# A change to a kernel

A Trainium2 kernel in raw Bass. Each change is traced through the code before it is run; then its result is given, and at the end why.

## The inputs

From the reference program:

~~~python
kernel_name = 'mk_early_fusion_d1_tok_img1024_r4_8d2848'
~~~

The reference program's inputs, by name, type and shape:

~~~text
x: float32 [16, 3, 96, 96]
txt: float32 [16, 128, 256]
L0_tok_W: float32 [768, 256]
L0_tok_b: float32 [256]
L0_tok_cls_token: float32 [1, 1, 256]
L0_attn_W_qkv: float32 [768, 256]
L0_attn_W_o: float32 [256, 256]
L0_ffn_router_w: float32 [256, 8]
L0_ffn_w1: float32 [8, 256, 1024]
L0_ffn_b1: float32 [8, 1024]
L0_ffn_w2: float32 [8, 1024, 256]
L0_ffn_b2: float32 [8, 256]
L0_ffn_gamma: float32 [8, 256]
L0_ffn_beta: float32 [8, 256]
~~~

## The kernel

This version passes the check below. Parts that the changes do not touch are left out, as marked.

~~~python
from contextlib import ExitStack
import numpy as np
import concourse.bass as bass
from concourse import mybir
F32 = mybir.dt.float32
F16 = mybir.dt.float16
BF16 = mybir.dt.bfloat16
I32 = mybir.dt.int32
U32 = mybir.dt.uint32
ALU = mybir.AluOpType
ACT = mybir.ActivationFunctionType
AX = mybir.AxisListType
P = 128
NB, CH, IMG, PATCH = 16, 3, 96, 16
GRID = IMG // PATCH
NPATCH = GRID * GRID
KP = CH * PATCH * PATCH // P
D = 256
KD = D // P
TXT = 128
S = 1 + NPATCH + TXT
SR = S + 1
TAIL = S - P
HEAD = 1 + NPATCH
NH, DK = 16, 16
PAIRS = NH // 2
E, FF = 8, 1024
KF = FF // P
N = NB * S
# ... lines 30 to 33 left out
WSCALE = 64.0
VSCALE = 8.0
# ... lines 36 to 42 left out
def wait_apart(eng, sem, value, stood):
    if not isinstance(value, int):
        value = eng.to_reg(value)
    eng.wait_ge(stood, 1)
    eng.wait_ge(sem, value)
# ... lines 48 to 50 left out
    def __call__(self, ins, alone=False):
# ... lines 52 to 57 left out
def stage_attention(nc, a, wts):
    W1H, W1L, W2H, W2L = wts
    with ExitStack() as ctx:
        sb = lambda n, s, d: ctx.enter_context(nc.sbuf_tensor(n, s, d))
        ps = lambda n, s, d=F32: ctx.enter_context(nc.psum_tensor(n, s, d))
        sem = lambda n: ctx.enter_context(nc.semaphore(n))
        ident = sb("ident", [P, P], F32)
        ident_h = sb("ident_h", [P, P], F16)
        ident_b = sb("ident_b", [P, P], BF16)
        mask_m = sb("mask_m", [P, P], BF16)
        mask_t = sb("mask_t", [P, S], BF16)
        cosT = sb("cosT", [P, 2, DK], F32)
        sinT = sb("sinT", [P, 2, DK], F32)
# ... lines 71 to 73 left out
        wq_h = sb("wq_h", [P, KD, 3 * D], F16)
        wq_l = sb("wq_l", [P, KD, 3 * D], F16)
        wo_h = sb("wo_h", [P, KD, D], F16)
        wo_l = sb("wo_l", [P, KD, D], F16)
        rw = sb("rw", [P, KD, E], F32)
# ... lines 79 to 83 left out
        ve1 = sb("ve1", [P, 2, 1], F32)
        rs1 = sb("rs1", [P, 2, 1], F32)
        xh = sb("xh", [P, KD, 2 * P], F16)
        xl = sb("xl", [P, KD, 2 * P], F16)
        rt1 = sb("rt1", [P, 2, 2 * D], F32)
# ... lines 89 to 96 stand in the diff
        mx_t = sb("mx_t", [P, 8], F32)
        mT_m = sb("mT_m", [2 * PAIRS, P], F16)
# ... lines 99 to 115 stand in the diff
        ve2 = sb("ve2", [P, 2, 1], F32)
        rs2 = sb("rs2", [P, 2, 1], F32)
        XR = sb("XR", [P, 2, 2, XROW], F32)
        lg = sb("lg", [P, 2, E], F32)
        m8 = sb("m8", [P, 2, 8], F32)
# ... lines 121 to 135 left out
        small = PT[:, :, :, :].rearrange("p a j t -> p (a j t)")
        wq32 = small[:, 0:3 * D * KD].rearrange("p (k f) -> p k f", k=KD)
        wo32 = small[:, 3 * D * KD:4 * D * KD].rearrange("p (k f) -> p k f", k=KD)
# ... lines 139 to 146 left out
        A6 = ps("A6", [P, 512])
        A7 = ps("A7", [P, 512])
        AQ = ps("AQ", [P, 2, 512])
        AS = [ps("AS0", [P, 512]), ps("AS1", [P, 512])]
        AT = [ps("AT0", [P, 512]), ps("AT1", [P, 512])]
# ... lines 152 to 159 stand in the diff
        block = ctx.enter_context(nc.Block())
        def await_(eng, name, value):
            if isinstance(value, int) and value <= 0:
                return
            eng.wait_ge(s[name], value)
        def there(b):
            return not isinstance(b, int) or 0 <= b < NB
# ... lines 167 to 177 left out
        def _(sp):
# ... lines 179 to 185 left out
            def load_rows(dst, b, landed):
# ... lines 187 to 189 left out
                sp.dma_start(dst[0:TAIL, 1, :], txt[bass.ds(b * TXT + P - HEAD, TAIL), :]).then_inc(landed, 16)
# ... lines 191 to 196 left out
            def move_maxima(b, par):
                sp.wait_ge(s["mt_ok"], 2 * b + 2)
                rows = QA[48:113:64, par]
                sp.dma_start(rows[:, :, 0:P], mT_m[:, :]).then_inc(s["mrow"], 16)
                for c, (a0, n, gap) in zip((0, 6), TAIL_UNITS):
                    for g in range(2):
                        sp.dma_start(rows[:, a0 + g * gap:a0 + g * gap + n, P:S],
                                     mT_t[c:c + 2 * n, 64 * g:64 * g + TAIL]).then_inc(s["mrow"], 16)
            def store_h2(b):
                sp.wait_ge(s["h2_ok"], b + 1)
                sp.dma_start(a["h2_rows"][bass.ds(b * S, P), :], HR[:, 0, :]).then_inc(s["h2_out"], 16)
                sp.dma_start(a["h2_rows"][bass.ds(b * S + P, TAIL), :], HR[0:TAIL, 1, :]).then_inc(s["h2_out"], 16)
# ... lines 209 to 212 left out
            sp.wait_ge(s["cleared"], 1)
            load_rows(H, 0, s["h_in"])
            load_w1(0)
            def one(b, par):
                if there(b + 1):
                    await_(sp, "xn_ok", b + 1)
                    load_rows(H, b + 1, s["h_in"])
                if there(b) and there(b - 1):
                    await_(sp, "wlo", 2 * b)
# ... lines 222 to 224 left out
                if there(b - 2):
# ... lines 226 to 228 left out
                    await_(sp, "x2_ok", normed)
                    await_(sp, "h2_out", stored)
                    load_rows(HR, b - 2, s["hr_in"])
                if there(b):
                    await_(sp, "wlo", 2 * b + 1)
                    load_w2(b)
                if there(b - 1):
                    move_maxima(b - 1, 1 - par)
            rounds(sp, one)
            sp.wait_ge(s["h2_out"], 32 * NB)
        @block.gpsimd
# ... lines 240 to 248 stand in the diff
                nc.gpsimd.memset(consts[:, i:i + 1], v)
            nc.gpsimd.memset(blk[:, :, 0, :, 48:SLOT], 0.0)
            nc.gpsimd.memset(blk[:, :, 1, :, 48:49], MSCALE)
            nc.gpsimd.memset(blk[:, :, 1, :, 49:SLOT], 0.0).then_inc(s["cleared"], 1)
            pool.wait_ge(s["const_in"], 16 * (len(CONSTS) + 1))
            nc.gpsimd.tensor_copy(dest[:, :, :], route_c[:, 18:22].rearrange("p (a b) -> p a b", a=2)).then_inc(s["ready"], 1)
            pool.wait_ge(s["cleared"], 1)
# ... lines 256 to 258 left out
            def rope(b):
                pool.wait_ge(s["rt_ok"], 3 * b + 3)
                await_(pool, "hi_ok", 4 * b)
                nc.gpsimd.tensor_tensor(rt1[:, :, :], rt1[:, :, :], rt2[:, :, :], ALU.add).then_inc(s["rope_ok"], 1)
            def lows(b):
                pool.wait_ge(s["hi_ok"], 4 * b + 4)
                r = rt1[:, :, :].rearrange("p a (q h d) -> p a q h d", q=2, h=NH)
                for q, slot in ((0, 2), (1, 1)):
                    nc.gpsimd.tensor_tensor(blk[:, :, q, :, slot * DK:(slot + 1) * DK], r[:, :, q],
                                            blk[:, :, q, :, 0:DK], ALU.subtract).then_inc(s["lo_ok"], 1)
            def select(b, units):
                for u in units:
                    a0, n = ST_UNITS[u // 2]
                    wait_apart(pool, s["exp_ok"], 8 * b + u + 1, s["cleared"])
                    v = PT[:, u % 2, a0:a0 + n, 0:P]
                    nc.gpsimd.affine_select(out=v, in_=v, compare_op=ALU.is_ge, fill=0.0, base=0,
                                            pattern=[[0, n], [1, P]], channel_multiplier=-1).then_inc(s["sel_ok"], 1)
            def select_tail(b):
                wait_apart(pool, s["exp_ok"], 8 * b + 8, s["cleared"])
# ... lines 278 to 288 stand in the diff
                nc.gpsimd.tensor_tensor(e1[:, :, :], ed[:, :, :], consts[:, 0:1].rearrange("p (o a) -> p o a", o=1).to_broadcast([P, 2, 1]),
                                        ALU.add).then_inc(s["gate_step"], 1)
                pool.wait_ge(s["gate_step"], 4 * b + 1)
                nc.gpsimd.tensor_tensor(XR[:, :, 0, D:D + 1], e1[:, :, :],
                                        consts[:, 1:2].rearrange("p (o a) -> p o a", o=1).to_broadcast([P, 2, 1]),
                                        ALU.pow).then_inc(s["gate_step"], 1)
                pool.wait_ge(s["gate_step"], 4 * b + 2)
                nc.gpsimd.tensor_tensor(XR[:, :, 1, D:D + 1], XR[:, :, 0, D:D + 1], ed[:, :, :], ALU.mult).then_inc(s["gate_step"], 1)
                step = consts[:, 2:3].rearrange("p (o a) -> p o a", o=1).to_broadcast([P, 2, 2])
                nc.gpsimd.tensor_tensor(dest[:, :, :], dest[:, :, :], step, ALU.add).then_inc(s["gate_step"], 1)
                pool.wait_ge(s["gate_step"], 4 * b + 4)
                nc.gpsimd.tensor_tensor(XR[:, :, :, D + 1:D + 2].rearrange("p a c o -> p a (c o)"), dest[:, :, :],
                                        consts[:, 3:4].rearrange("p (o a) -> p o a", o=1).to_broadcast([P, 2, 2]), ALU.add).then_inc(s["row_ok"], 1)
            def scatter(b):
                wait_apart(pool, s["row_ok"], b + 1, s["cleared"])
                pool.wait_ge(s["x2b_ok"], b + 1)
                pool.wait_ge(s["slot_ok"], b + 1)
                for half, n in ((0, P), (1, TAIL)):
# ... lines 307 to 311 left out
            def one(b, par):
                if there(b + 1) and there(b):
                    rsqrt(ve1, rs1, "rs1_ok", "ve1_ok", b + 1)
                if there(b - 3):
                    rsqrt(ve2, rs2, "rs2_ok", "ve2_ok", b - 3)
                if there(b - 2):
                    select(b - 2, range(6))
# ... lines 319 to 326 stand in the diff
                    gates(b - 3)
                    scatter(b - 3)
            rounds(pool, one)
            pool.wait_ge(s["scattered"], 64 * NB)
        @block.scalar
        def _(act):
            act.dma_start(pw, a["tok_w"].rearrange("(k p) d -> p k d", p=P)).then_inc(s["tokw_in"], 16)
            act.dma_start(pb, a["tok_b"].rearrange("(a d) -> a d", a=1).to_broadcast([P, D])).then_inc(s["tokb_in"], 16)
# ... lines 335 to 337 left out
            nc.scalar.activation(wq_h[:, :, :], wq32, ACT.Copy, scale=WSCALE).then_inc(s["wcv"], 1)
            nc.scalar.activation(wo_h[:, :, :], wo32, ACT.Copy, scale=WSCALE).then_inc(s["wcv"], 1)
            act.wait_ge(s["cleared"], 1)
            act.wait_ge(s["wcv"], 4)
            def x_high(b):
                act.wait_ge(s["xT_ps"], b + 1)
                nc.scalar.activation(xh[:, :, :], A6[:, :].rearrange("p (k t) -> p k t", k=KD), ACT.Copy).then_inc(s["xh_ok"], 1)
# ... lines 345 to 352 stand in the diff
                r = rt1[:, :, :].rearrange("p a (q h d) -> p a q h d", q=2, h=NH)
                for q, slot in ((0, 0), (1, 0), (0, 1), (1, 2)):
                    nc.scalar.activation(blk[:, :, q, :, slot * DK:(slot + 1) * DK], r[:, :, q], ACT.Copy).then_inc(s["hi_ok"], 1)
            def qa_evac(b, par, q):
                for u in range(2):
                    act.wait_ge(s["qa_ps"], 4 * b + 2 * q + u + 1)
                    await_(act, "st_ps", 8 * (b - 1))
                    src = AQ[:, u, :].bitcast(F16)[:, 0:4 * SR].rearrange("p (j t) -> p j t", j=4)[:, :, 0:S]
                    nc.scalar.activation((QA, KA)[q][:, par, 4 * u:4 * u + 4, 0:S], src, ACT.Copy).then_inc(s["qa_ev"], 1)
            def exps(b):
                await_(act, "pv_ps", b)
                u = 0
                for a0, n in ST_UNITS:
                    for odd in range(2):
                        u += 1
                        act.wait_ge(s["st_ps"], 8 * b + u)
                        nc.scalar.activation(PT[:, odd, a0:a0 + n, :],
                                             AT[odd][:, 0:n * S].rearrange("p (j t) -> p j t", j=n),
                                             ACT.Exp, scale=DK ** -0.5).then_inc(s["exp_ok"], 1)
                for odd in range(2):
                    u += 1
                    act.wait_ge(s["st_ps"], 8 * b + u)
# ... lines 375 to 397 stand in the diff
            def logits_copy(b):
                act.wait_ge(s["lg_ps"], b + 1)
                nc.scalar.activation(lg[:, :, :], A7[:, 0:2 * E].rearrange("p (a e) -> p a e", a=2), ACT.Copy).then_inc(s["lgc_ok"], 1)
            def gate_exp(b):
                act.wait_ge(s["df_ok"], b + 1)
                nc.scalar.activation(ed[:, :, :], df[:, :, :], ACT.Exp).then_inc(s["ed_ok"], 1)
            def one(b, par):
# ... lines 405 to 412 left out
                if there(b - 1):
                    w_high(b - 1, 1)
                if there(b - 2):
                    exps(b - 2)
# ... lines 417 to 424 stand in the diff
                    logits_copy(b - 3)
                    gate_exp(b - 3)
                if there(b):
                    w_high(b, 0)
# ... lines 429 to 431 left out
        def _(dve):
            dve.wait_ge(s["wcv"], 2)
            nc.vector.scalar_tensor_tensor(out=wq_l[:, :, :], in0=wq32, scalar=WSCALE, in1=wq_h[:, :, :],
                                           op0=ALU.mult, op1=ALU.subtract).then_inc(s["wcv"], 1)
            nc.vector.scalar_tensor_tensor(out=wo_l[:, :, :], in0=wo32, scalar=WSCALE, in1=wo_h[:, :, :],
                                           op0=ALU.mult, op1=ALU.subtract).then_inc(s["wcv"], 1)
# ... lines 438 to 442 left out
            dve.wait_ge(s["cleared"], 1)
# ... lines 444 to 452 left out
            def normed(src, mv, rs, dst):
                for half in range(2):
                    ins = nc.vector.tensor_scalar(dst[:, half], src[:, half, :], mv[:, half, 0:1], rs[:, half, :],
                                                  ALU.subtract, ALU.mult)
                return ins
            def norm1_stats(b):
                link = Chain(dve, s["norm_step"], b * 2, s["cleared"])
                dve.wait_ge(s["h_in"], 64 * b + 64)
                stats(link, H, st1, mv1, ve1).then_inc(s["ve1_ok"], 1)
            def norm1_apply(b):
                await_(dve, "rope_ok", b)
                dve.wait_ge(s["rs1_ok"], b + 1)
                normed(H, mv1, rs1, xn).then_inc(s["xn_ok"], 1)
            def x_low(b):
                dve.wait_ge(s["xh_ok"], b + 1)
                nc.vector.tensor_tensor(xl[:, :, :], A6[:, :].rearrange("p (k t) -> p k t", k=KD), xh[:, :, :],
                                        ALU.subtract).then_inc(s["xl_ok"], 1)
            def rotate(b):
                dve.wait_ge(s["qk_ps"], 2 * b + 2)
                await_(dve, "lo_ok", 2 * b)
                def heads(v):
                    return v.rearrange("p a (h n two) -> p a h n two", h=2 * NH, two=2)
                def table(v, which):
                    v = v[:, :, :].rearrange("p a (o n two) -> p a o n two", o=1, two=2)[:, :, :, :, which]
                    return v.to_broadcast([P, 2, 2 * NH, DK // 2])
                cs = cosT[:, :, :].rearrange("p a (o n) -> p a o n", o=1).to_broadcast([P, 2, 2 * NH, DK])
                nc.vector.tensor_tensor(rt1[:, :, :].rearrange("p a (h n) -> p a h n", n=DK),
                                        AQ[:, :, :].rearrange("p a (h n) -> p a h n", n=DK), cs, ALU.mult).then_inc(s["rt_ok"], 1)
                for even in range(2):
                    nc.vector.tensor_tensor(heads(rt2[:, :, :])[:, :, :, :, even], heads(AQ[:, :, :])[:, :, :, :, 1 - even],
                                            table(sinT, even), ALU.mult).then_inc(s["rt_ok"], 1)
            def maxima(b):
                u = 0
                for r in range(2):
                    for odd in range(2):
                        u += 1
                        dve.wait_ge(s["s_ps"], 8 * b + u)
                        nc.vector.tensor_reduce(mx_m[:, odd, 4 * r:4 * r + 4],
                                                AS[odd][:, :].rearrange("p (j t) -> p j t", j=4), AX.X, ALU.max).then_inc(s["s_max"], 1)
                for c0, (a0, n, gap) in zip((0, 6), TAIL_UNITS):
                    for odd in range(2):
                        u += 1
# ... lines 495 to 508 stand in the diff
                nc.vector.tensor_scalar(mT_t[:, :], AS[0][0:8, P:2 * P], -1.0 / MSCALE, None, ALU.mult).then_inc(s["mt_ok"], 1)
            def w_low(b, which):
                dve.wait_ge(s["whi"], 2 * b + which + 1)
                n, high, low = ((1, W1H, W1L), (4, W2H, W2L))[which]
                nc.vector.scalar_tensor_tensor(out=low[:, bass.ds(b * n, n), :], in0=stg[:, :].rearrange("p (a f) -> p a f", a=n),
                                               scalar=WSCALE, in1=high[:, bass.ds(b * n, n), :],
                                               op0=ALU.mult, op1=ALU.subtract).then_inc(s["wlo"], 1)
# ... lines 516 to 534 stand in the diff
                nc.vector.scalar_tensor_tensor(out=HR[:, :, :], in0=A7[:, :].rearrange("p (a t) -> p a t", a=2),
                                               scalar=1.0 / WSCALE, in1=HR[:, :, :], op0=ALU.mult, op1=ALU.add).then_inc(s["h2_ok"], 1)
                dve.wait_ge(s["h2_ok"], b + 1)
                stats(link, HR, st2, mv2, ve2).then_inc(s["ve2_ok"], 1)
            def norm2_apply(b):
                await_(dve, "scattered", 64 * b)
                dve.wait_ge(s["rs2_ok"], b + 1)
                normed(HR, mv2, rs2, XR[:, :, 0, 0:D]).then_inc(s["x2_ok"], 1)
            def choose(b, link):
                wait_apart(dve, s["lgc_ok"], b + 1, s["cleared"])
# ... lines 545 to 550 left out
                nc.vector.tensor_tensor(df[:, :, :], m8[:, :, 1:2], m8[:, :, 0:1], ALU.subtract).then_inc(s["df_ok"], 1)
                link(nc.vector.tensor_tensor(idf[:, :, :], i8[:, :, 0:2],
                                             route_c[:, 16:18].rearrange("p (a o) -> p a o", o=1).to_broadcast([P, 2, 2]), ALU.add))
# ... lines 554 to 562 left out
            def place(b, link):
                dve.wait_ge(s["rk_ps"], b + 1)
                link(nc.vector.tensor_tensor(rkb[:, :, :], A7[:, 32:32 + 2 * E].rearrange("p (a e) -> p a e", a=2),
                                             route_c[:, 8:16].rearrange("p (o e) -> p o e", o=1).to_broadcast([P, 2, E]), ALU.add))
                for c in range(2):
                    ins = nc.vector.tensor_tensor(prod[:, :, c, :], onehot[:, :, c, :], rkb[:, :, :], ALU.mult)
# ... lines 569 to 573 left out
            def one(b, par):
                link = Chain(dve, s["route_step"], (b - 3) * RS, s["cleared"])
# ... lines 576 to 582 left out
                    norm1_stats(b + 1)
                if there(b - 3):
                    residual(b - 3, link)
                    norm2_apply(b - 3)
                if there(b):
# ... lines 588 to 595 stand in the diff
                    choose(b - 3, link)
                if there(b):
# ... lines 598 to 605 stand in the diff
                if there(b - 2):
                    o_norm(b - 2)
            rounds(dve, one)
            nc.vector.tensor_copy(a["total"][:, :], run[:, 0, :])
        @block.tensor
        def _(pe):
            mm = nc.tensor.matmul
            pe.wait_ge(s["tokw_in"], 16)
            for k in range(KP):
                pe.wait_ge(patch_in[k], 16)
                for t, (r0, n) in enumerate(tok_tiles):
                    ins = mm(acc[t][0:n, :], pt[:, k, r0:r0 + n], pw[:, k, :], start=(k == 0), stop=(k == KP - 1))
# ... lines 618 to 621 left out
            pe.wait_ge(s["cleared"], 1)
            def three(out, xh_, xl_, wh_, wl_, start, stop):
                mm(out, xh_, wh_, start=start, stop=False)
                mm(out, xh_, wl_, start=False, stop=False)
                return mm(out, xl_, wh_, start=False, stop=stop)
            def turn(dst, src, done):
                for k in range(KD):
                    for half in range(2):
                        ins = nc.tensor.transpose(dst[:, k * 2 * P + half * P:k * 2 * P + half * P + P],
                                                  src[:, half, k * P:(k + 1) * P], ident[:, :])
# ... lines 632 to 638 stand in the diff
                    pe.wait_ge(s["xl_ok"], b + 1)
                    await_(pe, "qa_ev", 4 * b)
                for k in range(KD):
                    t = slice(half * P, half * P + P)
                    ins = three(AQ[:, half, :], xh[:, k, t], xl[:, k, t], wq_h[:, k, 0:2 * D], wq_l[:, k, 0:2 * D],
                                k == 0, k == KD - 1)
                ins.then_inc(s["qk_ps"], 1)
            def project_v(b):
                for half in range(2):
                    for k in range(KD):
                        t = slice(half * P, half * P + P)
                        ins = three(A6[:, half * D:(half + 1) * D], xh[:, k, t], xl[:, k, t],
                                    wq_h[:, k, 2 * D:3 * D], wq_l[:, k, 2 * D:3 * D], k == 0, k == KD - 1)
                ins.then_inc(s["v_ps"], 1)
            def qa_turn(b, q):
                if q == 0:
                    pe.wait_ge(s["lo_ok"], 2 * b + 2)
                else:
                    pe.wait_ge(s["qa_ev"], 4 * b + 2)
                for u in (2 * q, 2 * q + 1):
                    j0 = 4 * (u % 2)
                    out = AQ[:, u % 2, :].bitcast(F16)
                    for j in range(4):
                        for half, n in ((0, P), (1, TAIL)):
                            src = blk[0:n, half, q, 2 * (j0 + j):2 * (j0 + j) + 2, :].rearrange("p h d -> p (h d)")
                            ins = nc.tensor.transpose(out[:, j * SR + half * P:j * SR + half * P + n], src, ident_h[0:n, 0:n])
                    ins.then_inc(s["qa_ps"], 1)
            def wait_bank(b, u):
                await_(pe, "s_max", 8 * b + (u - 2))
            def scores(b, par):
                pe.wait_ge(s["qa_ev"], 4 * b + 4)
                await_(pe, "mt_ok", 2 * b)
                u = 0
                for r in range(2):
                    for odd in range(2):
                        u += 1
                        wait_bank(b, u)
                        mm(AS[odd][:, :].rearrange("p (j t) -> p j t", j=4), ident_b[:, :],
                           mask_m[:, :].rearrange("p (j t) -> p j t", j=1).to_broadcast([P, 4, P]), start=True, stop=False,
                           skip_group_check=True)
                        rows = slice(64 * odd, 64 * odd + 64)
                        for j in range(4):
                            ins = mm(AS[odd][:, j * P:(j + 1) * P], QA[rows, par, 4 * r + j, 0:P], KA[rows, par, 4 * r + j, 0:P],
                                     start=False, stop=(j == 3), skip_group_check=True)
                        ins.then_inc(s["s_ps"], 1)
                for a0, n, gap in TAIL_UNITS:
                    for odd in range(2):
                        u += 1
                        wait_bank(b, u)
                        mm(AS[odd][:, 0:n * S].rearrange("p (j t) -> p j t", j=n), ident_b[:, :],
                           mask_t[:, :].rearrange("p (j t) -> p j t", j=1).to_broadcast([P, n, S]),
                           start=True, stop=False, skip_group_check=True)
                        rows = slice(64 * odd, 64 * odd + 64)
                        for g in range(2):
                            for j in range(n):
                                jj = a0 + g * gap + j
                                ins = mm(AS[odd][64 * g:64 * g + TAIL, j * S:(j + 1) * S], QA[rows, par, jj, P:S],
                                         KA[rows, par, jj, 0:S], start=False, stop=True, skip_group_check=True)
                        ins.then_inc(s["s_ps"], 1)
            def maxima_turn(b):
                pe.wait_ge(s["s_max"], 8 * b + 8)
                nc.tensor.transpose(AS[0][0:2 * PAIRS, 0:P], mx_m[:, :, :].rearrange("p a j -> p (a j)"), ident[:, :])
                nc.tensor.transpose(AS[0][0:8, P:2 * P], mx_t[:, :], ident[:, :]).then_inc(s["mt_ps"], 1)
            def scores_turned(b, par, units):
                for u in units:
                    odd = u % 2
                    rows = slice(64 * odd, 64 * odd + 64)
# ... lines 706 to 712 stand in the diff
                        for j in range(n):
                            ins = mm(AT[odd][:, j * S:(j + 1) * S], KA[rows, par, a0 + j, 0:P], QA[rows, par, a0 + j, 0:S],
                                     start=True, stop=True, skip_group_check=True)
                    else:
                        for j in range(PAIRS):
                            ins = mm(AT[odd][0:TAIL, j * TAIL:(j + 1) * TAIL], KA[rows, par, j, P:S], QA[rows, par, j, P:S],
# ... lines 719 to 751 stand in the diff
                        t = slice(half * P, half * P + P)
                        ins = three(A7[:, half * D:(half + 1) * D], oh[:, k, t], ol[:, k, t], wo_h[:, k, :], wo_l[:, k, :],
                                    k == 0, k == KD - 1)
                ins.then_inc(s["pj_ps"], 1)
            def x2_turn(b):
                pe.wait_ge(s["x2_ok"], b + 1)
                turn(A7, XR[:, :, 0, 0:D], "x2t_ps")
            def logits(b):
                pe.wait_ge(s["x2t_ok"], b + 1)
                for half in range(2):
                    for k in range(KD):
                        ins = mm(A7[:, half * E:(half + 1) * E], x2T[:, k, half * P:(half + 1) * P], rw[:, k, :],
                                 start=(k == 0), stop=(k == KD - 1))
                ins.then_inc(s["lg_ps"], 1)
            def ranks(b):
                pe.wait_ge(s["cnt_ok"], b + 1)
                for half in range(2):
                    out = A7[:, 32 + half * E:32 + (half + 1) * E]
                    mm(out, upper[:, :], cnt[:, half, :], start=True, stop=False)
                    ins = mm(out, ones_b[:, 0:1].to_broadcast([P, P]), runb[:, half, :], start=False, stop=True)
                ins.then_inc(s["rk_ps"], 1)
            def one(b, par):
                if there(b - 1):
                    qa_turn(b - 1, 0)
                if there(b):
# ... lines 777 to 784 stand in the diff
                    scores_turned(b - 2, par, (0, 1))
                if there(b - 3):
                    project(b - 3)
                if there(b - 2):
                    scores_turned(b - 2, par, (2, 3))
# ... lines 790 to 799 left out
                if there(b - 1):
                    scores(b - 1, 1 - par)
                if there(b - 3):
                    logits(b - 3)
                if there(b - 1):
# ... lines 805 to 811 stand in the diff
RING = 4
FB = 2
def stage_experts(nc, a, wts):
    W1H, W1L, W2H, W2L = wts
    with ExitStack() as ctx:
        sb = lambda n, s, d: ctx.enter_context(nc.sbuf_tensor(n, s, d))
# ... lines 818 to 839 left out
        xh = sb("xh2", [P, 2, KD, TR], F16)
        xl = sb("xl2", [P, 2, KD, TR], F16)
        hf = sb("hf", [P, KF, TR], F32)
        hh = sb("hh", [P, 2, KF, TR], F16)
        hl = sb("hl", [P, 2, KF, TR], F16)
# ... lines 845 to 855 left out
        XT = [ctx.enter_context(nc.psum_tensor(f"XT{i}", [P, KD, TR], F32)) for i in range(2)]
# ... lines 857 to 873 left out
        def there(t):
            return not isinstance(t, int) or 0 <= t < TILES
        def await_(eng, sem_, value):
            if isinstance(value, int) and value <= 0:
                return
            eng.wait_ge(sem_, value)
# ... lines 880 to 883 left out
        def two_halves(rows):
            return rows.rearrange("(h p) c -> p h c", p=P)
        pads = pad[:, :].rearrange("p (h c) -> p h c", h=1).to_broadcast([P, 2, XROW])
# ... lines 887 to 891 left out
        def _(sp):
# ... lines 893 to 900 left out
            def load(t, c):
# ... lines 902 to 905 left out
                await_(sp, s["xt_ps"], free)
                await_(sp, s["gd_ok"], free)
                await_(sp, s["xb_ok"], free)
# ... lines 909 to 914 left out
        def _(pe):
            mm = nc.tensor.matmul
            pe.wait_ge(s["pad_ok"], 1)
            mm(XT[0][:, 0, 0:E], ones[:, :], a["total"][:, :], start=True, stop=True).then_inc(s["tot_ps"], 1)
            pe.wait_ge(s["c_in"], 16 * 4)
            pe.wait_ge(s["tab"], 1)
            def turn(t, c):
                x_arrived(pe, t, c)
                await_(pe, s["xl_ok"], t - 1)
                for k in range(KD):
                    for half in range(2):
                        ins = nc.tensor.transpose(XT[c % 2][:, k, half * P:(half + 1) * P], X[:, c, half, k * P:(k + 1) * P], ident[:, :])
                ins.then_inc(s["xt_ps"], 1)
            def up(t, c, e):
                par = c % 2
                pe.wait_ge(s["xl_ok"], t + 1)
                for bank in range(KF // FB):
                    await_(pe, s["h_ok"], (t - 1) * (KF // FB) + bank + 1)
                    for f in range(FB):
                        for k in range(KD):
                            off = k * FF + (bank * FB + f) * P
                            wh = W1H[:, :, :].rearrange("p a f -> p (a f)")[:, bass.ds(e * (KD * FF) + off, P)]
                            wl = W1L[:, :, :].rearrange("p a f -> p (a f)")[:, bass.ds(e * (KD * FF) + off, P)]
                            out = HP[bank][:, f, :]
                            mm(out, wh, xh[:, par, k, :], start=(k == 0), stop=False)
                            mm(out, wh, xl[:, par, k, :], start=False, stop=False)
                            ins = mm(out, wl, xh[:, par, k, :], start=False, stop=(k == KD - 1))
                    ins.then_inc(s["h_ps"], 1)
            def down(t, c, e):
                par = c % 2
                await_(pe, s["r_ok"], t - 1)
                for half in range(2):
                    rows = slice(half * P, (half + 1) * P)
                    for f in range(KF):
                        if half == 0 and f % FB == 0:
                            pe.wait_ge(s["hl_ok"], (KF // FB) * t + f // FB + 1)
                        wh = W2H[:, :, :].rearrange("p a f -> p (a f)")[:, bass.ds(e * (KF * D) + f * D, D)]
                        wl = W2L[:, :, :].rearrange("p a f -> p (a f)")[:, bass.ds(e * (KF * D) + f * D, D)]
                        mm(OP[par][:, half, :], hh[:, par, f, rows], wh, start=(f == 0), stop=False)
                        mm(OP[par][:, half, :], hh[:, par, f, rows], wl, start=False, stop=False)
                        ins = mm(OP[par][:, half, :], hl[:, par, f, rows], wh, start=False, stop=(f == KF - 1))
# ... lines 956 to 972 left out
        def _(act):
# ... lines 974 to 976 left out
            for dst, n in ((b2s, "b2"), (gam, "gamma"), (bet, "beta")):
                act.dma_start(dst[:, :, :].rearrange("p e d -> p (e d)"),
                              a[n].rearrange("(o e) d -> o (e d)", o=1).to_broadcast([P, E * D])).then_inc(s["params_in"], 16)
            act.wait_ge(s["tab"], 1)
            def x_high(t, c):
                act.wait_ge(s["xt_ps"], t + 1)
                await_(act, s["h_ps"], (KF // FB) * (t - 1))
                nc.scalar.activation(xh[:, c % 2], XT[c % 2][:, :, :], ACT.Copy).then_inc(s["xh_ok"], 1)
            def gelu(t, c, bank, e):
                n = (KF // FB) * t + bank + 1
                act.wait_ge(s["h_ps"], n)
                await_(act, s["hl_ok"], n - KF // FB)
# ... lines 989 to 992 left out
            def gelu_high(t, c, bank):
                if bank == 0:
                    await_(act, s["o_ps"], t - 1)
                act.wait_ge(s["h_ok"], (KF // FB) * t + bank + 1)
                f = slice(FB * bank, FB * bank + FB)
                nc.scalar.activation(hh[:, c % 2, f, :], hf[:, f, :], ACT.Copy).then_inc(s["hh_ok"], 1)
# ... lines 999 to 1009 left out
        def _(dve):
# ... lines 1011 to 1043 left out
            def x_low(t, c):
                dve.wait_ge(s["xh_ok"], t + 1)
                nc.vector.tensor_tensor(xl[:, c % 2], XT[c % 2][:, :, :], xh[:, c % 2],
                                        ALU.subtract).then_inc(s["xl_ok"], 1)
                x_arrived(dve, t, c)
                await_(dve, s["y_ok"], t - (RING - 1))
                nc.vector.tensor_copy(gd[:, c], X[:, c, :, D:D + 2]).then_inc(s["gd_ok"], 1)
            def gelu_low(t, c, banks):
                for bank in banks:
                    f = slice(FB * bank, FB * bank + FB)
                    dve.wait_ge(s["hh_ok"], (KF // FB) * t + bank + 1)
                    nc.vector.tensor_tensor(hl[:, c % 2, f, :], hf[:, f, :], hh[:, c % 2, f, :], ALU.subtract).then_inc(s["hl_ok"], 1)
            CH = 3
            def residual(t, c, link):
                dve.wait_ge(s["o_ps"], t + 1)
                dve.wait_ge(s["xb_ok"], t + 1)
                nc.vector.scalar_tensor_tensor(out=r[:, :, :], in0=OP[c % 2][:, :, :], scalar=1.0 / WSCALE, in1=xb[:, c % 2],
                                               op0=ALU.mult, op1=ALU.add).then_inc(s["r_ok"], 1)
# ... lines 1062 to 1069 left out
            def normed(t, c, link):
                dve.wait_ge(s["rs_ok"], t + 1)
                link(nc.vector.tensor_tensor(rg[:, :, :], rs[:, :, :], gd[:, c, :, 0:1], ALU.mult))
                await_(dve, s["y_ok"], t)
# ... lines 1074 to 1077 left out
                await_(dve, y_out[c % 2], 32 * (t // 2) if isinstance(t, int) else (t - c % 2) * 16)
# ... lines 1079 to 1106 left out
        def _(pool):
# ... lines 1108 to 1114 left out
            def biased(t, c):
                e = expert_of(pool, t)
                x_arrived(pool, t, c)
                await_(pool, s["r_ok"], t - 1)
# ... lines 1119 to 1128 left out
            def scaled(t):
                e = expert_of(pool, t)
                pool.wait_ge(s["nrm_ok"], t + 1)
                nc.gpsimd.tensor_tensor(nrm[:, :, :], nrm[:, :, :], of_expert(gam, e), ALU.mult).then_inc(s["scaled_ok"], 1)
# ... lines 1133 to 1150 left out
        sb = lambda n, s, d: ctx.enter_context(nc.sbuf_tensor(n, s, d))
# ... lines 1152 to 1213 left out
    for half, n in ((0, P), (1, TAIL)):
# ... lines 1215 to 1226 left out
    for half in range(2):
# ... lines 1228 to 1265 left out
~~~

## The check

Each version is built for the chip and then run in the instruction-level simulator with its race detector on. The run must end, and the outputs must be finite and agree with the reference within bounds. A version can fail by a data race, a semaphore race, a deadlock, NaN or inf, wrong values, a read of memory that it has not written, or a refusal by the build. The simulator fills memory that was never written with NaN and refuses most reads of bytes that still belong to an earlier tile.

## Change 1, to the kernel above

~~~diff
--- before.py
+++ after.py
@@ -89,8 +89,8 @@
         rt2 = sb("rt2", [P, 2, 2 * D], F32)
         xn = rt2[:, :, 0:D]
         blk = sb("blk", [P, 2, 2, NH, SLOT], F16)
-        VH = sb("VH", [P, 2, 2, NH, DK + 1], F16)
-        VL = sb("VL", [P, 2, 2, NH, DK + 1], F16)
+        VZ = sb("VZ", [P, 2, 2, NH, 2 * DK], F32)
+        onesZ = sb("onesZ", [P, 2, 2 * DK], F32)
         QA = sb("QA", [P, 2, PAIRS, SR], F16)
         KA = sb("KA", [P, 2, PAIRS, SR], F16)
         mx_m = sb("mx_m", [P, 2, PAIRS], F32)
@@ -99,17 +99,10 @@
         mT_t = sb("mT_t", [8, P], F16)
         PT = sb("PT", [P, 2, PAIRS, S], F32)
         PTt = sb("PTt", [P, 2, PAIRS, TAIL], F32)
-        PH = sb("PH", [P, 2, PAIRS, S], F16)
-        PL = PT[:, :, :, :].rearrange("p a j t -> p (a j t)").bitcast(F16)\
-            .rearrange("p (a j t two) -> p a j t two", a=2, j=PAIRS, two=2)[:, :, :, :, 0]
-        PLt = PTt[:, :, :, :].rearrange("p a j t -> p (a j t)").bitcast(F16)\
-            .rearrange("p (a j t two) -> p a j t two", a=2, j=PAIRS, two=2)[:, :, :, :, 0]
-        PHt = sb("PHt", [P, 2, PAIRS, TAIL], F16)
-        rec = sb("rec", [P, 2, NH], F32)
-        On = sb("On", [P, 2, D], F32)
+        oT = sb("oT", [P, KD, S], F32)
         ohl = sb("ohl", [P, 2, KD, 2 * P], F16)
         oh, ol = ohl[:, 0], ohl[:, 1]
-        x2T = ohl[:, :, :, :].rearrange("p a k t -> p (a k t)").bitcast(F32).rearrange("p (k t) -> p k t", k=KD)
+        x2T = sb("x2T", [P, KD, 2 * P], F32)
         HR = sb("HR", [P, 2, D], F32)
         st2 = sb("st2", [P, 2, 6], F32)
         mv2 = sb("mv2", [P, 2, 2], F32)
@@ -152,8 +145,8 @@
         acc = [A7[:, 0:D], AQ[:, 0, 0:D], AQ[:, 1, 0:D], AS[0][:, 0:D], AS[1][:, 0:D]]
         names = ("tokw_in tokb_in emb_mm emb_ok pe_out const_in qwo_in h_in hr_in wst cleared ready wcv whi wlo "
                  "ve1_ok rs1_ok xn_ok xT_ps xh_ok xl_ok qk_ps v_ps v_ok rt_ok rope_ok hi_ok lo_ok "
-                 "qa_ps qa_ev s_ps s_max mt_ps mt_ok mrow st_ps exp_ok sel_ok ph_ok pl_ok pl_odd_ok vl_ok pv_ps on_ok "
-                 "ot_ps oh_ok ol_ok pj_ps h2_ok h2_out gate_step lgc_ok ve2_ok rs2_ok x2_ok x2b_ok x2t_ps x2t_ok "
+                 "qa_ps qa_ev s_ps s_max mt_ps mt_ok mrow st_ps exp_ok sel_ok pv_ps rc_ok on_ok "
+                 "oh_ok ol_ok pj_ps h2_ok h2_out gate_step lgc_ok ve2_ok rs2_ok x2_ok x2b_ok x2t_ps x2t_ok "
                  "lg_ps df_ok ed_ok cnt_ok rk_ps slot_ok row_ok scattered norm_step route_step").split()
         s = {n: sem(n) for n in names}
         patch_in = [sem(f"patch_in{k}") for k in range(KP)]
@@ -240,9 +233,12 @@
         def _(pool):
             nc.gpsimd.memset(H[:, 1, :], 0.0)
             nc.gpsimd.memset(HR[:, 1, :], 0.0)
-            nc.gpsimd.memset(On[:, 1, :], 0.0)
-            nc.gpsimd.memset(VH[:, :, :, :, DK:DK + 1], VSCALE)
-            nc.gpsimd.memset(VL[:, :, :, :, DK:DK + 1], 0.0)
+            nc.gpsimd.memset(ohl[:, :, :, S:2 * P], 0.0)
+            nc.gpsimd.memset(VZ[:, :, :, 0:NH:2, DK:2 * DK], 0.0)
+            nc.gpsimd.memset(VZ[:, :, :, 1:NH:2, 0:DK], 0.0)
+            for odd in range(2):
+                nc.gpsimd.memset(onesZ[:, odd, odd * DK:(odd + 1) * DK], 1.0)
+                nc.gpsimd.memset(onesZ[:, odd, (1 - odd) * DK:(2 - odd) * DK], 0.0)
             nc.gpsimd.memset(run[:, :, :], 0.0)
             nc.gpsimd.memset(mhalf[:, :, :], -0.5)
             for i, v in enumerate((1.0, -1.0, 2.0 * S, 0.0)):
@@ -278,11 +274,6 @@
                 v = PTt[0:TAIL, :, :, :].rearrange("p a j t -> p (a j) t")
                 nc.gpsimd.affine_select(out=v, in_=v, compare_op=ALU.is_ge, fill=0.0, base=0,
                                         pattern=[[0, 2 * PAIRS], [1, TAIL]], channel_multiplier=-1).then_inc(s["sel_ok"], 1)
-            def weights_low(b):
-                pool.wait_ge(s["ph_ok"], 3 * b + 2)
-                nc.gpsimd.tensor_tensor(PL[:, 1], PT[:, 1], PH[:, 1], ALU.subtract).then_inc(s["pl_odd_ok"], 1)
-                pool.wait_ge(s["ph_ok"], 3 * b + 3)
-                nc.gpsimd.tensor_tensor(PLt[0:TAIL], PTt[0:TAIL], PHt[0:TAIL], ALU.subtract).then_inc(s["pl_odd_ok"], 1)
             def gates(b):
                 pool.wait_ge(s["ed_ok"], b + 1)
                 await_(pool, "scattered", 64 * b)
@@ -319,8 +310,6 @@
                     select_tail(b - 2)
                 if there(b):
                     rope(b)
-                if there(b - 2):
-                    weights_low(b - 2)
                 if there(b):
                     lows(b)
                 if there(b - 3):
@@ -345,8 +334,10 @@
             def v_copy(b, par):
                 act.wait_ge(s["v_ps"], b + 1)
                 await_(act, "pv_ps", b - 1)
-                nc.scalar.activation(VH[:, par, :, :, 0:DK], A6[:, :].rearrange("p (a h d) -> p a h d", a=2, h=NH),
-                                     ACT.Copy, scale=VSCALE / WSCALE).then_inc(s["v_ok"], 1)
+                v = A6[:, :].rearrange("p (a h d) -> p a h d", a=2, h=NH)
+                for odd in range(2):
+                    nc.scalar.activation(VZ[:, par, :, odd:NH:2, odd * DK:(odd + 1) * DK], v[:, :, odd:NH:2, :],
+                                         ACT.Copy, scale=1.0 / WSCALE).then_inc(s["v_ok"], 1)
             def highs(b):
                 act.wait_ge(s["rope_ok"], b + 1)
                 await_(act, "qa_ps", 4 * b)
@@ -375,23 +366,18 @@
                     nc.scalar.activation(PTt[0:TAIL, odd, :, :],
                                          AT[odd][0:TAIL, 0:PAIRS * TAIL].rearrange("p (j t) -> p j t", j=PAIRS),
                                          ACT.Exp, scale=DK ** -0.5).then_inc(s["exp_ok"], 1)
-            def weights_high(b):
-                for odd in range(2):
-                    act.wait_ge(s["sel_ok"], 7 * b + 5 + odd)
-                    nc.scalar.activation(PH[:, odd], PT[:, odd], ACT.Copy).then_inc(s["ph_ok"], 1)
-                act.wait_ge(s["sel_ok"], 7 * b + 7)
-                nc.scalar.activation(PHt[0:TAIL], PTt[0:TAIL], ACT.Copy).then_inc(s["ph_ok"], 1)
             def w_high(b, which):
                 act.wait_ge(s["wst"], 32 * b + 16 * which + 16)
                 n, high = ((1, W1H), (4, W2H))[which]
                 nc.scalar.activation(high[:, bass.ds(b * n, n), :], stg[:, :].rearrange("p (a f) -> p a f", a=n),
                                      ACT.Copy, scale=WSCALE).then_inc(s["whi"], 1)
             def o_high(b):
-                act.wait_ge(s["ot_ps"], b + 1)
-                nc.scalar.activation(oh, A7[:, :].rearrange("p (k t) -> p k t", k=KD), ACT.Copy).then_inc(s["oh_ok"], 1)
+                act.wait_ge(s["on_ok"], b + 1)
+                await_(act, "pj_ps", b)
+                nc.scalar.activation(oh[:, :, 0:S], oT[:, :, :], ACT.Copy).then_inc(s["oh_ok"], 1)
             def x2_turned(b):
                 act.wait_ge(s["x2t_ps"], b + 1)
-                nc.scalar.activation(x2T, A7[:, :].rearrange("p (k t) -> p k t", k=KD), ACT.Copy).then_inc(s["x2t_ok"], 1)
+                nc.scalar.activation(x2T[:, :, :], A7[:, :].rearrange("p (k t) -> p k t", k=KD), ACT.Copy).then_inc(s["x2t_ok"], 1)
             def x2_copy(b):
                 act.wait_ge(s["x2_ok"], b + 1)
                 nc.scalar.activation(XR[:, :, 1, 0:D], XR[:, :, 0, 0:D], ACT.Copy).then_inc(s["x2b_ok"], 1)
@@ -417,8 +403,6 @@
                 if there(b - 3):
                     x2_turned(b - 3)
                     x2_copy(b - 3)
-                if there(b - 2):
-                    weights_high(b - 2)
                 if there(b):
                     highs(b)
                 if there(b - 3):
@@ -495,14 +479,6 @@
                         dve.wait_ge(s["s_ps"], 8 * b + u)
                         nc.vector.tensor_reduce(mx_t[:, c0 + odd * n:c0 + odd * n + n],
                                                 AS[odd][:, 0:n * S].rearrange("p (j t) -> p j t", j=n), AX.X, ALU.max).then_inc(s["s_max"], 1)
-            def weights_low(b):
-                dve.wait_ge(s["ph_ok"], 3 * b + 1)
-                nc.vector.tensor_tensor(PL[:, 0], PT[:, 0], PH[:, 0], ALU.subtract).then_inc(s["pl_ok"], 1)
-            def v_low(b, par):
-                dve.wait_ge(s["v_ok"], b + 1)
-                nc.vector.scalar_tensor_tensor(out=VL[:, par, :, :, 0:DK], in0=A6[:, :].rearrange("p (a h d) -> p a h d", a=2, h=NH),
-                                               scalar=VSCALE / WSCALE, in1=VH[:, par, :, :, 0:DK],
-                                               op0=ALU.mult, op1=ALU.subtract).then_inc(s["vl_ok"], 1)
             def maxima_turned(b):
                 dve.wait_ge(s["mt_ps"], b + 1)
                 nc.vector.tensor_scalar(mT_m[:, :], AS[0][0:2 * PAIRS, 0:P], -1.0 / MSCALE, None, ALU.mult).then_inc(s["mt_ok"], 1)
@@ -516,19 +492,15 @@
             RS = 11
             def o_norm(b):
                 dve.wait_ge(s["pv_ps"], b + 1)
-                await_(dve, "ot_ps", b)
-                sums = [AT[half][:, 0:NH * (DK + 1)].rearrange("p (h d) -> p h d", h=NH) for half in range(2)]
-                nc.vector.reciprocal(rec[:, 0, :], sums[0][:, :, DK]).then_inc(s["on_ok"], 1)
-                nc.vector.reciprocal(rec[0:TAIL, 1, :], sums[1][0:TAIL, :, DK]).then_inc(s["on_ok"], 1)
-                dve.wait_ge(s["on_ok"], 4 * b + 2)
-                for half, n in ((0, P), (1, TAIL)):
-                    nc.vector.tensor_tensor(On[0:n, half, :].rearrange("p (h d) -> p h d", h=NH), sums[half][0:n, :, 0:DK],
-                                            rec[0:n, half, :].rearrange("p (h a) -> p h a", a=1).to_broadcast([n, NH, DK]),
-                                            ALU.mult).then_inc(s["on_ok"], 1)
+                await_(dve, "oh_ok", b)
+                await_(dve, "ol_ok", b)
+                both = [bank[:, 0:KD * S].rearrange("p (k t) -> p k t", k=KD) for bank in AT]
+                nc.vector.reciprocal(oT[:, :, :], both[1]).then_inc(s["rc_ok"], 1)
+                dve.wait_ge(s["rc_ok"], b + 1)
+                nc.vector.tensor_tensor(oT[:, :, :], both[0], oT[:, :, :], ALU.mult).then_inc(s["on_ok"], 1)
             def o_low(b):
                 dve.wait_ge(s["oh_ok"], b + 1)
-                nc.vector.tensor_tensor(ol, A7[:, :].rearrange("p (k t) -> p k t", k=KD), oh,
-                                        ALU.subtract).then_inc(s["ol_ok"], 1)
+                nc.vector.tensor_tensor(ol[:, :, 0:S], oT[:, :, :], oh[:, :, 0:S], ALU.subtract).then_inc(s["ol_ok"], 1)
             def residual(b, link):
                 dve.wait_ge(s["pj_ps"], b + 1)
                 dve.wait_ge(s["hr_in"], 64 * b + 64)
@@ -588,8 +560,6 @@
                     rotate(b)
                 if there(b - 1):
                     maxima(b - 1)
-                if there(b - 2):
-                    weights_low(b - 2)
                 if there(b + 1) and there(b):
                     norm1_apply(b + 1)
                 if there(b - 3):
@@ -598,8 +568,6 @@
                     w_low(b, 0)
                 if there(b - 1):
                     maxima_turned(b - 1)
-                if there(b):
-                    v_low(b, par)
                 if there(b - 3):
                     place(b - 3, link)
                     assert link.n == RS, link.n
@@ -632,7 +600,7 @@
                 ins.then_inc(s[done], 1)
             def x_turn(b):
                 pe.wait_ge(s["xn_ok"], b + 1)
-                await_(pe, "vl_ok", b)
+                await_(pe, "v_ok", 2 * b)
                 turn(A6, xn, "xT_ps")
             def project_qk(b, half):
                 if half == 0:
@@ -706,7 +674,7 @@
                     if u >= 2:
                         wait_apart(pe, s["exp_ok"], 8 * b + u - 1, s["cleared"])
                     elif u == 0:
-                        await_(pe, "on_ok", 4 * b)
+                        await_(pe, "on_ok", b)
                         wait_apart(pe, s["mrow"], 80 * b + 80, s["cleared"])
                     if u < 6:
                         a0, n = ST_UNITS[u // 2]
@@ -719,33 +687,29 @@
                                      start=True, stop=True, skip_group_check=True)
                     ins.then_inc(s["st_ps"], 1)
             def values(b, par):
-                w = DK + 1
-                pe.wait_ge(s["vl_ok"], b + 1)
-                for odd in range(2):
-                    pe.wait_ge(*((s["pl_ok"], b + 1), (s["pl_odd_ok"], 2 * b + 1))[odd])
-                    for h in range(odd, NH, 2):
-                        wh, wl = PH[:, odd, h // 2, 0:P], PL[:, odd, h // 2, 0:P]
-                        out = AT[0][:, h * w:(h + 1) * w]
-                        mm(out, wh, VH[:, par, 0, h, :], start=True, stop=False, skip_group_check=True)
-                        mm(out, wh, VL[:, par, 0, h, :], start=False, stop=False, skip_group_check=True)
-                        mm(out, wl, VH[:, par, 0, h, :], start=False, stop=True, skip_group_check=True)
-            def values_tail(b, par):
-                w = DK + 1
-                pe.wait_ge(s["pl_odd_ok"], 2 * b + 2)
-                for h in range(NH):
-                    odd, j = h % 2, h // 2
-                    out = AT[1][0:TAIL, h * w:(h + 1) * w]
-                    for n, wh, wl, half in ((P, PH[:, odd, j, P:S], PL[:, odd, j, P:S], 0),
-                                            (TAIL, PHt[0:TAIL, odd, j, :], PLt[0:TAIL, odd, j, :], 1)):
-                        mm(out, wh, VH[0:n, par, half, h, :], start=(half == 0), stop=False, skip_group_check=True)
-                        mm(out, wh, VL[0:n, par, half, h, :], start=False, stop=False, skip_group_check=True)
-                        ins = mm(out, wl, VH[0:n, par, half, h, :], start=False, stop=(half == 1), skip_group_check=True)
+                pe.wait_ge(s["v_ok"], 2 * b + 2)
+                wait_apart(pe, s["exp_ok"], 8 * b + 8, s["cleared"])
+                for c in range(2):
+                    wait_apart(pe, s["sel_ok"], 7 * b + (4, 6)[c], s["cleared"])
+                    for odd in range(2):
+                        for what in range(2):
+                            for j in range(4 * c, 4 * c + 4):
+                                rows = slice(32 * (j % 4), 32 * (j % 4) + 32)
+                                weights = (VZ[:, par, 0, 2 * j + odd, :], onesZ[:, odd, :])[what]
+                                mm(AT[what][rows, c * S:(c + 1) * S], weights, PT[:, odd, j, :],
+                                   start=(c == 0 and odd == 0), stop=False, skip_group_check=True)
+                wait_apart(pe, s["sel_ok"], 7 * b + 7, s["cleared"])
+                for c in range(2):
+                    for odd in range(2):
+                        for what in range(2):
+                            for j in range(4 * c, 4 * c + 4):
+                                rows = slice(32 * (j % 4), 32 * (j % 4) + 32)
+                                weights = (VZ[0:TAIL, par, 1, 2 * j + odd, :], onesZ[0:TAIL, odd, :])[what]
+                                ins = mm(AT[what][rows, c * S + P:(c + 1) * S], weights, PTt[0:TAIL, odd, j, :],
+                                         start=False, stop=(c == 1 and odd == 1), skip_group_check=True)
                 ins.then_inc(s["pv_ps"], 1)
-            def o_turn(b):
-                pe.wait_ge(s["on_ok"], 4 * b + 4)
+            def project(b):
                 await_(pe, "slot_ok", b)
-                turn(A7, On, "ot_ps")
-            def project(b):
                 pe.wait_ge(s["ol_ok"], b + 1)
                 for half in range(2):
                     for k in range(KD):
@@ -777,8 +741,6 @@
                     x_turn(b)
                 if there(b - 1):
                     qa_turn(b - 1, 1)
-                if there(b - 3):
-                    o_turn(b - 3)
                 if there(b):
                     project_qk(b, 0)
                 if there(b - 2):
@@ -805,7 +767,6 @@
                     maxima_turn(b - 1)
                 if there(b - 2):
                     values(b - 2, par)
-                    values_tail(b - 2, par)
                 if there(b - 3):
                     ranks(b - 3)
             rounds(pe, one)
~~~

### Trace

1. The diff, hunk by hunk.
   - SBUF: `VH`, `VL`, `PH`, `PL`, `PHt`, `PLt`, `rec`, `On` go; `VZ`, `onesZ`, `oT` and a separate `x2T` come.
   - Semaphores: `ph_ok pl_ok pl_odd_ok vl_ok ot_ps` go, `rc_ok` comes; `v_ok` counts 2 per image, `on_ok` 1.
   - Pool: memsets of the `ohl` padding, the `VZ` zero halves and `onesZ`; `weights_low` goes.
   - ACT: `v_copy` writes `VZ` in two pieces; `weights_high` goes; `o_high` reads `oT`; `x2_turned` writes the new `x2T`.
   - DVE: `weights_low` and `v_low` go; `o_norm` writes `oT`; `o_low` reads `oT`.
   - PE: `x_turn` waits on `v_ok`, `scores_turned` on `on_ok` at b; `values` is rewritten; `values_tail` and `o_turn` go; `project` takes the `slot_ok` wait.

2. Space. Removed per partition: 2176 + 2176 + 5280 + 1184 + 128 + 2048 = 12992 bytes. Added: 8192 + 256 + 1320 + 2048 = 11816. Use falls. PSUM allocation is unchanged, and 2·165 = 330 fp32 columns fit in a 512-column bank.

3. Layout of `values`. For j = 0, odd = 0, `VZ[:, par, 0, 0, :]` has V in columns 0:16 and zeros in 16:32; odd = 1 has them the other way. The output is 32 partitions by 165 queries at `32 * (j % 4)`. Head 2j+odd, element d lands on feature 32j+16odd+d. For j = 5 this is 160+16odd+d: chunk c = 1, rows 32 to 63, as computed. `project` contracts feature chunk k against `wo_h[:, k, :]`, so c equals k. The ones operand puts each head's denominator on the same 16 rows.

4. Does one `start` per quadrant serve both chunks? At c = 0, odd = 0 the four j values take four quadrants in each bank, each with `start=True`. The Trainium skill (PSUM page) says this clears the bits of the whole bank in the quadrants written. Columns 0:165 are overwritten, odd = 1 adds. At c = 1, odd = 0, columns 165:330 have clear bits and are overwritten, odd = 1 adds. The tail adds to 128:165 and 293:330. M = 32 fills a quadrant exactly, so no neighbour's bits are disturbed. The last matmul in each quadrant carries stop, and `skip_group_check=True` is set throughout.

5. Are the operands legal? Both are fp32, from partition 0 in SBUF; the moving width is 165 or 37. Output starts are 0, 32, 64, 96, the column positions the TensorE page allows. Different column tiles may share a bank. A 37-row operand follows 128-row operands into one bank, as the removed tail code also did, and the sums add in program order. An unseen builder limit on fp32 at column 96 is not shown.

6. Which writes precede the reads of `PT`? Unit widths must satisfy n·165 ≤ 512, and six units cover eight pairs. The waits are `7 * b + (4, 6)[c]`. `ST_UNITS` is left out; with at most three pairs per unit, eight pairs in three pairs of units must be at least 3,3,2 in some order, so pairs 0 to 3 lie within the first two entries unless the order is 2,3,3, where 0 to 4 still do. Four selects therefore cover c = 0, six cover c = 1, and 7 covers `PTt`. `exp_ok` at 8b+8 covers the unselected columns 128:165 and ACT's last reads of `AT`. For b = 0 the values are 4, 6, 7 and 8; for b = 15 they are 109, 111, 112 and 128.

7. Can next-image exps overwrite `PT` early? `await_(act, "pv_ps", b)` waits for the values of image b-1. That count also implies every select of b-1, because PE waited for 7 of them. The removed ACT waits leave no opening.

8. `VZ`. The memsets of `0:NH:2` at 16:32 and `1:NH:2` at 0:16 cover exactly the halves `v_copy` never writes. The head step of 64 elements times 8 equals the half step of 512, so the outer dims merge; unmerged there are four free dims, the ISA count. `v_copy` has three free dims on both sides. ACT and PE both wait on `cleared`, whose increment rides the last memset on Pool. `pv_ps` at b-1 guards reuse of parity slots. PE waits `v_ok` 2b+2, both pieces. `x_turn` waits 2b, so both reads of `A6` for the previous image are finished. DVE no longer reads V from `A6`.

9. `o_norm`. `pv_ps` b+1 precedes the reads of `AT`. The reciprocal reads one PSUM operand; the product takes one from PSUM and `oT` from SBUF, so the one-PSUM-input rule holds. `rc_ok` b+1 separates the dependent DVE operations. Before `oT` is rewritten, `oh_ok` b and `ol_ok` b show both readers of the previous image finished. Every query has at least key 0 unmasked, so no sum is zero; all 128 rows and 330 columns were written.

10. `AT` reuse: `on_ok` b at u = 0 means the product of b-1 is done, and it followed the reciprocal's completion, so both banks are free.

11. `oh` and `ol`. ACT waits `on_ok` b+1 and `pj_ps` b, so the previous project no longer reads `oh`. DVE waits `oh_ok` b+1, which carries the same guarantee for `ol` and completion of `oT`. Columns 165:256 are zeroed before `cleared`, never overwritten, and `x2T` no longer shares those bytes. The padding rows of `HR` thus get zero projection, as with the zeroed `On`. Lines 121 to 135, where setup aliases may stand, are left out; none is shown on `ohl`.

12. `x2T`: ACT writes after `x2t_ps` b+1. That transpose follows `logits(b-1)` on PE, and the TensorE page states matmuls complete in program order, so the old reader is done.

13. `A7`: `o_turn` held `slot_ok` b; `project` now holds it ahead of its first write. `place(b-1)` has then read the ranks. `residual` still waits `pj_ps`.

14. Could the new waits cycle? In round i, ACT's `o_high(i-3)` needs DVE's `o_norm(i-3)` of round i-1 and the project of round i-1. `o_norm(i-2)` needs oh and ol of i-3, earlier in its round or on ACT. PE's `values(i-2)` needs selects and exps that the removed chain also demanded. `v_ok` is a weaker wait than `vl_ok`. No edge points forward.

15. Numbers: V is scaled by 1/64 against unit ones, replacing 8/64 against 8; fp32 products replace the fp16 pairs. The ratio is the same.

16. Weighing: no fault follows from the printed lines. The riskiest access is the second chunk's accumulation in `AT`, which the whole-bank clear of `start=(c == 0 and odd == 0)` closes; the leftovers are builder limits and hidden aliases. The forecast is a pass.

Verdict before the run: it passes the check (chance of passing: 80 in 100).

### Result

The version passed the check. It also gave the right result on a Trainium2 chip.

## Why change 1 passed

A near version failed with a data race:

~~~text
PsumBankConflict: PSUM bank conflict (core 0): PE WRITE(AT0) and the earlier Activation READ(AT0) both use PSUM bank 6, partitions 0-31, and nothing orders them: the earlier instruction is Activation instruction #40 and engine PE is only synchronized with Activation instructions through #39.
Prior Instruction I-900 : ACT Activation wait:S[st_ps]>=7 out=[dt.float32@PTt_set:[[592, 37], [1, 296]]] in=[dt.float32@AT0_set:[[512, 37], [1, 296]], 0, 0.25, 0] func=ActivationFunctionType.Exp  update:S[exp_ok]++1
[cut]
~~~

From that version to this one:

~~~diff
--- before.py
+++ after.py
@@ -689,6 +689,7 @@
             def values(b, par):
                 pe.wait_ge(s["v_ok"], 2 * b + 2)
+                wait_apart(pe, s["exp_ok"], 8 * b + 8, s["cleared"])
                 for c in range(2):
-                    pe.wait_ge(s["sel_ok"], 7 * b + (4, 6)[c])
+                    wait_apart(pe, s["sel_ok"], 7 * b + (4, 6)[c], s["cleared"])
                     for odd in range(2):
                         for what in range(2):
@@ -698,5 +699,5 @@
                                 mm(AT[what][rows, c * S:(c + 1) * S], weights, PT[:, odd, j, :],
                                    start=(c == 0 and odd == 0), stop=False, skip_group_check=True)
-                pe.wait_ge(s["sel_ok"], 7 * b + 7)
+                wait_apart(pe, s["sel_ok"], 7 * b + 7, s["cleared"])
                 for c in range(2):
                     for odd in range(2):
~~~

The place most likely to break was the first write of `values` into `AT[0]`. The last two score units put the tail scores into `AT[0]` and `AT[1]`, and ACT reads them with its seventh and eighth exps. The new `values` writes both banks at once. At u = 7 `scores_turned` had only required `exp_ok` at 8b+6, and `sel_ok` at 7b+4 proves at most early exps, because the selects before `select_tail` wait for `exp_ok` at 8b+u+1. Only the third select wait, 7b+7, implies 8b+8, and it comes after the main loops.

The near version lacked `wait_apart(pe, s["exp_ok"], 8 * b + 8, s["cleared"])`. Its message names a PE write to AT0 against the Activation read that waits `S[st_ps]>=7`, has 37 partitions in and writes PTt: the seventh exp of image 0. PE was synchronized through Activation #39, the read is #40. The added line stands before the first matmul and covers both tail reads.

In the earlier kernel `values` waited for `pl_ok`, which follows `ph_ok`, incremented by ACT instructions queued after all the exps; that cover went with `weights_high`. The rule, that two engines may not use one bank and quadrant unordered, is stated by the message and by the Trainium skill's PSUM page.

The trace in hindsight. The forecast was right. Step 6 decided it: it says that `exp_ok` at 8b+8 covers "ACT's last reads of `AT`". Step 16 instead named the second chunk's accumulation as the riskiest access, while the near run shows the exp wait was the one that mattered. The result settles the doubts of step 5 about fp32 operands at output start 96 and of step 8 about the memset's dimensions: both build and run. Step 6 rested on the left-out `ST_UNITS`, bounded by bank width, and step 11 on left-out aliases; the pass shows no harm from either.

To carry over. When a conversion stage between an engine's PSUM reads and the next matmuls into those banks is removed, check that the remaining waits still reach that engine's last read of each bank before the first new write.
